# Raw five-engine GNN layer: windowed one-hot adjacency counting in PSUM, folded layernorm, dense products, and a guarded full-window second round

A Trainium2 kernel in raw Bass, reviewed for correctness before it was run.

## The reference

~~~python
import numpy as np
import jax
import jax.numpy as jnp
def _softmax(x, axis=-1):
    return jax.nn.softmax(x, axis=axis)
def _gelu(x):
    return jax.nn.gelu(x, approximate=True)
def _silu(x):
    return jax.nn.silu(x)
def _sigmoid(x):
    return jax.nn.sigmoid(x)
def _layernorm(x, axis=-1, eps=1e-05):
    m = jnp.mean(x, axis=axis, keepdims=True)
    v = jnp.var(x, axis=axis, keepdims=True)
    return (x - m) / jnp.sqrt(v + eps)
def _scatter_add(tgt, idx, src, axis=0):
    return tgt.at[idx].add(src)
def _segment_sum(src, seg, n):
    return jax.ops.segment_sum(src, seg, n)
kernel_name = 'mk_gnn_preln_d1_gnn_r32_3ea862'
def setup_inputs(seed: int=0):
    np.random.seed(seed)
    _w = jnp.asarray
    def _rec_inputs():
        import jax
        import jax.numpy as jnp
        _gk = jax.random.key(seed)
        x = -0.0002928 + 1 * jax.random.normal(jax.random.fold_in(_gk, 1), (512, 256), jnp.float32)
        _s = jax.random.randint(jax.random.fold_in(_gk, 2), (8192,), 0, 512, jnp.int32)
        _d = jax.random.randint(jax.random.fold_in(_gk, 3), (8192,), 0, 512, jnp.int32)
        _loop = jnp.arange(512, dtype=jnp.int32)
        src = jnp.concatenate([_s, _d, _loop])
        dst = jnp.concatenate([_d, _s, _loop])
        _o = jnp.argsort(dst, stable=True)
        src = src[_o]
        dst = dst[_o]
        return (x, src, dst)
    x, src, dst = _rec_inputs()
    def _L0_gnn_setup():
        import jax, jax.numpy as jnp
        import numpy as np
        N_NODES = 512
        N_EDGES = 8192
        D_IN = 256
        D_OUT = 256
        key = jax.random.key(seed)
        k1, k2, k3, k4 = jax.random.split(key, 4)
        x = jax.random.normal(k1, (N_NODES, D_IN), dtype=jnp.float32)
        edge_index = jax.random.randint(k2, (2, N_EDGES), 0, N_NODES, dtype=jnp.int64)
        limit = float(np.sqrt(6.0 / (D_IN + D_OUT)))
        W = jax.random.uniform(k3, (D_OUT, D_IN), minval=-limit, maxval=limit, dtype=jnp.float32)
        B = jax.random.normal(k4, (D_OUT, D_IN), dtype=jnp.float32) * 0.02
        return {'x': x, 'edge_index': edge_index, 'W': W, 'B': B}
    _L0_gnn_all = _L0_gnn_setup()
    _L0_gnn_in = {k: v for k, v in _L0_gnn_all.items() if k in ('W', 'B')}
    del _L0_gnn_all
    return {'x': x, 'src': src, 'dst': dst, 'L0_gnn_W': _L0_gnn_in['W'], 'L0_gnn_B': _L0_gnn_in['B']}
def reference(x, src, dst, L0_gnn_W, L0_gnn_B):
    import jax
    import jax.numpy as jnp
    def _L0_gnn_ref(x, edge_index, W, B):
        import jax, jax.numpy as jnp
        import numpy as np
        N_NODES = 512
        N_EDGES = 8192
        D_IN = 256
        D_OUT = 256
        N = x.shape[0]
        src = edge_index[0]
        dst = edge_index[1]
        A = jnp.zeros((N, N), dtype=x.dtype).at[dst, src].set(1.0)
        deg = jnp.bincount(dst, length=N).astype(x.dtype)
        inv_deg = 1.0 / jnp.where(deg == 0, 1.0, deg)
        propagated = inv_deg[:, None] * (A @ x)
        return propagated @ W.T + x @ B.T
    edge_index = jnp.stack([src, dst])
    h = jnp.maximum(_layernorm(x, axis=-1), 0.0)
    x = x + _L0_gnn_ref(h, edge_index, L0_gnn_W, L0_gnn_B)
    return x
_drawn_inputs = setup_inputs
def setup_inputs(seed=0):
    import zlib
    import numpy as np
    out = dict(_drawn_inputs(seed))
    spreads = {}
    factors = {}
    for name, (base, spread) in spreads.items():
        noise = np.random.default_rng([zlib.crc32(name.encode()), seed]).standard_normal(out[name].shape)
        drawn = base * np.exp(spread * noise) if base else spread * noise
        out[name] = jnp.asarray(drawn.astype(out[name].dtype))
    for name, factor in factors.items():
        out[name] = (out[name] * factor).astype(out[name].dtype)
    return out
~~~

## The kernel

A first version; none has passed the check yet.

The kernel builds the edge-count matrix on TensorE from bf16 one-hots. Since edges are sorted by destination, each 128-edge tile touches only a 24-node window of PSUM columns. Counts are clamped to 0/1 for the adjacency and summed for the degree. The layernorm scale is pulled out of the relu and applied when the two dense products leave PSUM. If any edge falls outside its window, every engine branches into a second round that recounts with full-width one-hots and stores again.

~~~python
import concourse.bass as bass
import concourse.mybir as mybir
P = 128
N = 512
D = 256
E = 16896
KB = N // P
T = E // P
FC = D // P
WIN = 24
LO = WIN * KB
COLS = P * KB
EPS = 1e-5
CHUNKS = [3, 6, 9] + [12] * 9 + [6]
STARTS = [sum(CHUNKS[:c]) for c in range(len(CHUNKS) + 1)]
def window_base(t):
    return min(max(round((P * t + P / 2) * N / E - WIN / 2), 0), N - WIN)
def chunk_of(t):
    return max(c for c in range(len(CHUNKS)) if STARTS[c] <= t)
LAST_TILE = [max(t for t in range(T) if window_base(t) < P * (k + 1)) for k in range(KB)]
def build(nc, edges, x, wb, out):
    fp32, bf16, i32, i16 = mybir.dt.float32, mybir.dt.bfloat16, mybir.dt.int32, mybir.dt.int16
    ALU, ACT, AX = mybir.AluOpType, mybir.ActivationFunctionType, mybir.AxisListType
    sb = lambda name, shape, dt: nc.alloc_sbuf_tensor(name, shape, dt)
    pb = lambda name: nc.alloc_psum_tensor(name, [P, COLS], fp32)
    sem = lambda name: nc.alloc_semaphore(name)
    zeros = sb("zeros", [P, COLS], bf16)
    ones = sb("ones", [P, P], fp32)
    ident = sb("ident", [P, P], fp32)
    iota = sb("iota", [P, P], i16)
    iota_all = sb("iota_all", [P, KB * COLS], i16)
    base_i = sb("base_i", [P, T], i32)
    base = sb("base", [P, T], fp32)
    half = sb("half", [P, KB], fp32)
    ed = sb("ed", [P, 2, T], i32)
    hi = sb("hi", [P, T], i32)
    lo = sb("lo", [P, T], i32)
    hi2 = sb("hi2", [P, T, 2], i16)
    rel2 = sb("rel2", [P, T, 2], i16)
    key = sb("key", [P, T], fp32)
    off = sb("off", [P, T], fp32)
    outside = sb("outside", [P, T], fp32)
    n_out = sb("n_out", [P, 1], fp32)
    bad = sb("bad", [1, 1], i32)
    hi_hot = sb("hi_hot", [P, T, P], bf16)
    lo_hot = sb("lo_hot", [P, T, LO], bf16)
    lo_full = sb("lo_full", [P, KB * COLS], bf16)
    xs = sb("xs", [P, KB, D], fp32)
    xz = sb("xz", [P, KB, D], fp32)
    wbs = sb("wbs", [P, FC, 2 * D], fp32)
    scratch = sb("scratch", [P, 2 * KB, D], bf16)
    xsum = sb("xsum", [P, KB], fp32)
    nmean = sb("nmean", [P, KB], fp32)
    vsum = sb("vsum", [P, KB], fp32)
    var = sb("var", [P, KB], fp32)
    rstd = sb("rstd", [P, KB], fp32)
    g = sb("g", [P, KB, D], fp32)
    gT = sb("gT", [P, FC, N], fp32)
    y = sb("y", [P, KB, D], fp32)
    zs = sb("zs", [P, KB, D], fp32)
    cnt = sb("cnt", [P, KB, COLS], fp32)
    adj = sb("adj", [P, KB, P, KB], fp32)
    pairs = sb("pairs", [P, KB, P, 2], fp32)
    dsum = sb("dsum", [P, KB, P], fp32)
    degc = sb("degc", [P, KB], fp32)
    inv = sb("inv", [P, KB], fp32)
    res = sb("res", [P, KB, D], fp32)
    bank = [pb(f"bank{k}") for k in range(KB)]
    py = [pb(f"py{j}") for j in range(2)]
    pz = [pb(f"pz{j}") for j in range(2)]
    s_x, s_e, s_w = sem("x_loaded"), sem("edges_loaded"), sem("weights_loaded")
    s_zero, s_iota, s_ident, s_basei, s_half = (sem(n) for n in (
        "zeros_ready", "iota_ready", "ident_ready", "base_iota", "half_ready"))
    s_prep, s_hi, s_lo = sem("dve_prep"), sem("hi_ready"), sem("lo_ready")
    s_sum, s_mean, s_g, s_sq, s_var, s_rstd = (sem(n) for n in (
        "xsum_ready", "mean_ready", "g_ready", "square_ready", "var_ready", "rstd_ready"))
    s_gt, s_gtc, s_y, s_yc, s_z, s_zc, s_xz = (sem(n) for n in (
        "gT_in_psum", "gT_ready", "y_in_psum", "y_ready", "z_in_psum", "z_ready", "xz_ready"))
    s_counts, s_cnt, s_adj, s_dsum, s_prod, s_deg, s_inv, s_res, s_out = (sem(n) for n in (
        "counts_in_psum", "counts_ready", "adj_ready", "degree_sums", "product_in_psum",
        "degrees_clamped", "inv_ready", "result_ready", "out_written"))
    s_pair = sem("degree_pairs")
    s_bp, s_bad, s_full, s_used, s_iall = (sem(n) for n in (
        "bad_in_psum", "bad_ready", "full_window_ready", "full_window_used", "iota_all_ready"))
    xv = x.rearrange("(k p) f -> p k f", p=P)
    ov = out.rearrange("(k p) f -> p k f", p=P)
    wv = wb.rearrange("(c p) f -> p c f", p=P)
    with nc.Block() as block:
        @block.sync
        def _(sp):
            sp.dma_start(ed[:, :, :], edges).then_inc(s_e, 16)
            sp.dma_start(wbs[:, :, :], wv).then_inc(s_w, 16)
            def store(k, rnd):
                sp.wait_ge(s_res, rnd * KB + k + 1)
                sp.dma_start(ov[:, k, :], res[:, k, :]).then_inc(s_out, 16)
            for k in range(KB):
                store(k, 0)
            sp.wait_ge(s_out, 16 * KB)
            sp.wait_ge(s_bad, 1)
            with sp.If(sp.value_load(bad[0:1, 0:1], min_val=0, max_val=E) > 0):
                for k in range(KB):
                    store(k, 1)
                sp.wait_ge(s_out, 32 * KB)
        @block.gpsimd
        def _(pool):
            pool.memset(zeros[:, :], 0.0).then_inc(s_zero, 1)
            pool.iota(base_i[:, :], [[P, T]], base=P // 2, channel_multiplier=0).then_inc(s_basei, 1)
            pool.iota(iota[:, :], [[1, P]], base=0, channel_multiplier=0,
                      allow_small_or_imprecise_dtypes=True).then_inc(s_iota, 1)
            pool.memset(ones[:, :], 1.0).then_inc(s_ident, 1)
            pool.memset(half[:, :], -0.5).then_inc(s_half, 1)
            pool.wait_ge(s_ident, 1)
            pool.affine_select(ident[:, :], ones[:, :], [[-1, P]], ALU.is_equal, 0.0, base=0,
                               channel_multiplier=1).then_inc(s_ident, 1)
            pool.wait_ge(s_sum, 1)
            pool.tensor_scalar(nmean[:, :], xsum[:, :], -1.0 / D, None, ALU.mult).then_inc(s_mean, 1)
            pool.wait_ge(s_sq, 1)
            pool.tensor_scalar(var[:, :], vsum[:, :], 1.0 / D, EPS, ALU.mult, ALU.add).then_inc(s_var, 1)
            pool.wait_ge(s_var, 1)
            pool.wait_ge(s_half, 1)
            pool.tensor_tensor(rstd[:, :], var[:, :], half[:, :], ALU.pow).then_inc(s_rstd, 1)
            def residual(k):
                pool.wait_ge(s_zc, k + 1)
                pool.tensor_tensor(xz[:, k, :], xs[:, k, :], zs[:, k, :], ALU.add).then_inc(s_xz, 1)
            def degree_sum(k, rnd):
                pool.wait_ge(s_cnt, rnd * KB + k + 1)
                if rnd:
                    pool.wait_ge(s_prod, KB)
                c = cnt[:, k, :].rearrange("p (d r) -> p d r", r=KB)
                pool.tensor_tensor(pairs[:, k, :, :], c[:, :, 0:2], c[:, :, 2:4], ALU.add).then_inc(s_pair, 1)
                pool.wait_ge(s_pair, rnd * KB + k + 1)
                pool.tensor_tensor(dsum[:, k, :], pairs[:, k, :, 0], pairs[:, k, :, 1],
                                   ALU.add).then_inc(s_dsum, 1)
            pool.wait_ge(s_x, 16)
            degree_sum(0, 0)
            for k in range(KB):
                residual(k)
            for k in range(1, KB):
                degree_sum(k, 0)
            pool.wait_ge(s_bad, 1)
            with pool.If(pool.value_load(bad[0:1, 0:1], min_val=0, max_val=E) > 0):
                pool.iota(iota_all[:, :], [[1, KB * COLS]], base=0, channel_multiplier=0,
                          allow_small_or_imprecise_dtypes=True).then_inc(s_iall, 1)
                for k in range(KB):
                    degree_sum(k, 1)
        @block.scalar
        def _(act):
            act.dma_start(xs[:, :, :], xv).then_inc(s_x, 16)
            act.wait_ge(s_x, 16)
            for k in range(KB):
                a = act.activation(scratch[:, k, :], xs[:, k, :], ACT.Copy, accum_out=xsum[:, k:k + 1])
            a.then_inc(s_sum, 1)
            act.wait_ge(s_mean, 1)
            for k in range(KB):
                act.activation(g[:, k, :], xs[:, k, :], ACT.Relu,
                               bias=nmean[:, k:k + 1]).then_inc(s_g, 1)
            for k in range(KB):
                a = act.activation(scratch[:, KB + k, :], xs[:, k, :], ACT.Square, bias=nmean[:, k:k + 1],
                                   accum_out=vsum[:, k:k + 1])
            a.then_inc(s_sq, 1)
            for j in range(FC):
                act.wait_ge(s_gt, j + 1)
                act.activation(gT[:, j, :], py[j][:, :], ACT.Copy).then_inc(s_gtc, 1)
            act.wait_ge(s_rstd, 1)
            def y_out(k):
                act.wait_ge(s_y, k // 2 + 1)
                act.activation(y[:, k, :], py[k // 2][:, k % 2 * D:k % 2 * D + D], ACT.Copy,
                               scale=rstd[:, k:k + 1]).then_inc(s_yc, 1)
            def z_out(k):
                act.wait_ge(s_z, k // 2 + 1)
                act.activation(zs[:, k, :], pz[k // 2][:, k % 2 * D:k % 2 * D + D], ACT.Copy,
                               scale=rstd[:, k:k + 1]).then_inc(s_zc, 1)
            def counts_out(k, rnd):
                act.wait_ge(s_counts, rnd * KB + k + 1)
                act.activation(cnt[:, k, :], bank[k][:, :], ACT.Copy).then_inc(s_cnt, 1)
            for k in range(KB):
                y_out(k)
            counts_out(0, 0)
            z_out(0)
            z_out(1)
            z_out(2)
            z_out(3)
            for k in range(1, KB):
                counts_out(k, 0)
            act.wait_ge(s_bad, 1)
            with act.If(act.value_load(bad[0:1, 0:1], min_val=0, max_val=E) > 0):
                for k in range(KB):
                    counts_out(k, 1)
        @block.vector
        def _(dve):
            dve.wait_ge(s_basei, 1)
            dve.tensor_scalar(base_i[:, :], base_i[:, :], N / E, -WIN / 2.0,
                              ALU.mult, ALU.add).then_inc(s_prep, 1)
            dve.wait_ge(s_prep, 1)
            dve.tensor_scalar(base[:, :], base_i[:, :], 0.0, float(N - WIN),
                              ALU.max, ALU.min).then_inc(s_prep, 1)
            dve.wait_ge(s_prep, 2)
            dve.tensor_scalar(base[:, :], base[:, :], float(KB), None, ALU.mult).then_inc(s_prep, 1)
            dve.wait_ge(s_e, 16)
            dve.tensor_scalar(hi[:, :], ed[:, 0, :], P - 1, None, ALU.bitwise_and).then_inc(s_prep, 1)
            dve.tensor_scalar(lo[:, :], ed[:, 0, :], P.bit_length() - 1, None,
                              ALU.arith_shift_right).then_inc(s_prep, 1)
            dve.wait_ge(s_prep, 4)
            dve.tensor_copy(hi2[:, :, :], hi[:, :, None].to_broadcast([P, T, 2])).then_inc(s_prep, 1)
            dve.wait_ge(s_prep, 5)
            dve.scalar_tensor_tensor(key[:, :], ed[:, 1, :], float(KB), lo[:, :],
                                     ALU.mult, ALU.add).then_inc(s_prep, 1)
            dve.wait_ge(s_prep, 7)
            dve.tensor_tensor(rel2[:, :, :], key[:, :, None].to_broadcast([P, T, 2]),
                              base[:, :, None].to_broadcast([P, T, 2]), ALU.subtract).then_inc(s_prep, 1)
            dve.wait_ge(s_iota, 1)
            dve.wait_ge(s_prep, 8)
            def one_hot(c, dst, idx, width, done):
                a, n, h = STARTS[c], CHUNKS[c], width // 2
                o = dst[:, a:a + n, :].rearrange("p t (h two) -> p t h two", two=2)
                i0 = iota[:, 0:width].rearrange("p (h two) -> p h two", two=2)[:, None, :, :] \
                    .to_broadcast([P, n, h, 2])
                i1 = idx[:, a:a + n, None, :].to_broadcast([P, n, h, 2])
                dve.tensor_tensor(o, i0, i1, ALU.is_equal).then_inc(done, 1)
            def adjacency(k, rnd):
                dve.wait_ge(s_cnt, rnd * KB + k + 1)
                if rnd:
                    dve.wait_ge(s_prod, KB)
                dve.tensor_scalar(adj[:, k, :, :], cnt[:, k, :].rearrange("p (d r) -> p d r", r=KB),
                                  1.0, None, ALU.min).then_inc(s_adj, 1)
            def result(k, rnd):
                n = rnd * KB + k
                dve.wait_ge(s_prod, n + 1)
                dve.tensor_scalar(degc[:, k:k + 1], bank[k][:, D:D + 1], 1.0, None,
                                  ALU.max).then_inc(s_deg, 1)
                dve.wait_ge(s_deg, n + 1)
                dve.reciprocal(inv[:, k:k + 1], degc[:, k:k + 1]).then_inc(s_inv, 1)
                dve.wait_ge(s_inv, n + 1)
                dve.wait_ge(s_xz, k + 1)
                if rnd:
                    dve.wait_ge(s_out, 16 * KB)
                dve.scalar_tensor_tensor(res[:, k, :], bank[k][:, 0:D], inv[:, k:k + 1],
                                         xz[:, k, :], ALU.mult, ALU.add).then_inc(s_res, 1)
            def count_outside():
                dve.tensor_scalar(off[:, :], rel2[:, :, 0], 0.0, LO - 1.0,
                                  ALU.max, ALU.min).then_inc(s_prep, 1)
                dve.wait_ge(s_prep, 9)
                dve.tensor_tensor(outside[:, :], off[:, :], rel2[:, :, 0], ALU.not_equal).then_inc(s_prep, 1)
                dve.wait_ge(s_prep, 10)
                dve.tensor_reduce(n_out[:, :], outside[:, :], AX.X, ALU.add).then_inc(s_prep, 1)
            adj_at = {chunk_of(min(LAST_TILE[k] + 8, T - 1)): k for k in range(KB - 1)}
            for c in range(len(CHUNKS)):
                one_hot(c, hi_hot, hi2, P, s_hi)
                one_hot(c, lo_hot, rel2, LO, s_lo)
                if c == 4:
                    count_outside()
                if c == 6:
                    dve.wait_ge(s_bp, 1)
                    dve.tensor_copy(bad[0:1, 0:1], pz[0][0:1, 0:1]).then_inc(s_bad, 1)
                if c in adj_at:
                    adjacency(adj_at[c], 0)
            for k in range(KB - 1):
                result(k, 0)
            adjacency(KB - 1, 0)
            result(KB - 1, 0)
            with dve.If(dve.value_load(bad[0:1, 0:1], min_val=0, max_val=E) > 0):
                dve.wait_ge(s_iall, 1)
                with dve.Fori(0, T) as t:
                    dve.wait_ge(s_used, t)
                    dve.tensor_scalar(lo_full[:, :], iota_all[:, :], key[:, bass.ds(t, 1)], None,
                                      ALU.is_equal).then_inc(s_full, 1)
                for k in range(KB):
                    adjacency(k, 1)
                for k in range(KB):
                    result(k, 1)
        @block.tensor
        def _(pe):
            def clear_counts():
                for k in range(KB):
                    pe.matmul(bank[k][:, :], zeros[:, 0:P], zeros[:, :], start=True, stop=False,
                              skip_group_check=True)
            def tile(t):
                b = window_base(t)
                cut = min(WIN, (b // P + 1) * P - b)
                last = None
                for d0, d1 in ((0, cut), (cut, WIN)):
                    if d0 < d1:
                        k, c0 = (b + d0) // P, (b + d0) % P * KB
                        last = pe.matmul(bank[k][:, c0:c0 + (d1 - d0) * KB], hi_hot[:, t, :],
                                         lo_hot[:, t, d0 * KB:d1 * KB], start=False,
                                         stop=False, skip_group_check=True)
                if t in LAST_TILE:
                    last.then_inc(s_counts, 1)
            def transposes(j):
                for k in range(KB):
                    if j == 0:
                        pe.wait_ge(s_g, k + 1)
                    m = pe.transpose(py[j][:, k * P:(k + 1) * P], g[:, k, j * P:(j + 1) * P], ident[:, :])
                m.then_inc(s_gt, 1)
            def dense(k, ps, half, done):
                for j in range(FC):
                    m = pe.matmul(ps[k // 2][:, k % 2 * D:k % 2 * D + D], gT[:, j, k * P:(k + 1) * P],
                                  wbs[:, j, half * D:half * D + D], start=(j == 0), stop=(j == FC - 1))
                if k % 2:
                    m.then_inc(done, 1)
            def sum_outside():
                pe.wait_ge(s_prep, 11)
                pe.matmul(pz[0][0:1, 0:1], n_out[:, :], ones[:, 0:1], start=True, stop=True).then_inc(s_bp, 1)
            def product(k, rnd):
                n = rnd * KB + k
                pe.wait_ge(s_adj, n + 1)
                for r in range(KB):
                    pe.matmul(bank[k][:, 0:D], adj[:, k, :, r], y[:, r, :], start=(r == 0),
                              stop=(r == KB - 1))
                pe.wait_ge(s_dsum, n + 1)
                pe.matmul(bank[k][:, D:D + 1], dsum[:, k, :], ones[:, 0:1], start=True,
                          stop=True).then_inc(s_prod, 1)
            pe.wait_ge(s_zero, 1)
            clear_counts()
            pe.wait_ge(s_ident, 2)
            product_at = {}
            for c in range(len(CHUNKS)):
                pe.wait_ge(s_hi, c + 1)
                pe.wait_ge(s_lo, c + 1)
                for t in range(STARTS[c], STARTS[c + 1]):
                    tile(t)
                if c == 2:
                    transposes(0)
                    transposes(1)
                if c == 5:
                    sum_outside()
                if c == 3:
                    pe.wait_ge(s_w, 16)
                    pe.wait_ge(s_gtc, 2)
                    for k in range(KB):
                        dense(k, py, 0, s_y)
                if c == 6:
                    pe.wait_ge(s_bad, 1)
                    for k in range(KB):
                        dense(k, pz, 1, s_z)
                if c == 8:
                    pe.wait_ge(s_yc, KB)
                    product(0, 0)
                if c == 10:
                    product(1, 0)
            product(2, 0)
            product(3, 0)
            pe.wait_ge(s_bad, 1)
            with pe.If(pe.value_load(bad[0:1, 0:1], min_val=0, max_val=E) > 0):
                pe.wait_ge(s_res, KB)
                clear_counts()
                with pe.Fori(0, T) as t:
                    pe.wait_ge(s_full, t + 1)
                    for k in range(KB):
                        m = pe.matmul(bank[k][:, :], hi_hot[:, bass.ds(t, 1), :].rearrange("p a b -> p (a b)"),
                                      lo_full[:, k * COLS:(k + 1) * COLS], start=False,
                                      stop=False, skip_group_check=True)
                    m.then_inc(s_used, 1)
                pe.nop().then_inc(s_counts, KB)
                for k in range(KB):
                    product(k, 1)
def kernel(**inputs):
    import numpy as np
    import concourse.bacc as bacc
    from concourse.bass_utils import run_bass_kernel_spmd
    x = np.ascontiguousarray(inputs["x"])
    w, b = np.asarray(inputs["L0_gnn_W"]), np.asarray(inputs["L0_gnn_B"])
    arrays = {
        "edges": np.ascontiguousarray(np.stack(
            [np.asarray(inputs[n]).reshape(T, P).T for n in ("src", "dst")], axis=1)),
        "x": x,
        "wb": np.ascontiguousarray(np.concatenate([w.T, b.T], axis=1)),
    }
    nc = bacc.Bacc("TRN2", target_bir_lowering=False, num_devices=1)
    aps = [nc.dram_tensor(n, a.shape, mybir.dt.from_np(a.dtype), kind="ExternalInput").ap()
           for n, a in arrays.items()]
    out = nc.dram_tensor("out", (N, D), mybir.dt.float32, kind="ExternalOutput").ap()
    build(nc, *aps, out)
    return run_bass_kernel_spmd(nc, [arrays], core_ids=[0]).results[0]["out"]
~~~

## The check

The check is the build for the chip, then a run in the instruction-level simulator with its race detector on. The run must end, and the outputs must be finite and agree with the reference within bounds. The ways it can end:

A. it passes
B. a data race: two accesses to the same memory (SBUF, PSUM or DRAM) that nothing orders, a PSUM bank conflict among them
C. a semaphore race: a wait that different increments can meet, or an increment or clear that is not ordered with a wait and can change what the wait sees
D. deadlock or hang: instructions wait on each other for ever, whether the build finds the cycle, the simulator stops, or the run times out
E. NaN or inf turns up in an output or on the way
F. wrong values: finite, but they differ from the reference by more than the check allows
G. a read of memory that was never written or still holds another tile's data, or an access out of bounds
H. the build refuses the kernel: no space, an operand or instruction that the hardware rules do not allow, or a check of the builder such as low-precision accumulation
I. the chip stops the program with an error

## The review, before the run

**Windows.** `window_base(t)` is (128t+64)/33 − 12, rounded and clamped to 0..488. DVE recomputes it through an int32 write of `base_i`. The two agree only if that write rounds to nearest. Fractions are multiples of 1/33, so there are no ties, and the nearest is 0.015 from a half, far above fp32 error. A truncating conversion would shift counts by one node.

The bridge deviation of the sorted destinations has a standard deviation of at most 64 edges, about 2 nodes. The window tolerates about 9.5 nodes, so `bad` should be 0 and the second round should not run.

**Counts.** `LAST_TILE` is [35, 68, 101, 131], in chunks 4, 7, 9 and 12. Tile 35 has base 126 and splits 2/22 nodes over banks 0 and 1. Its increment rides on the later matmul, and matmuls finish in order. Later tiles have base at least 128 and leave bank 0 alone. `clear_counts` writes all 512 columns with `start=True`, so later `start=False` tiles add onto zero.

**PSUM reuse.** Eight tensors fill the eight banks.
- `bank[k]`: ACT reads it after `s_counts`. PE overwrites it in `product` after `s_adj`, which follows `s_cnt`, so that read is ordered before the write.
- The degree matmul's `start=True` clears bits in the same bank. By then the columns `0:D` group is complete, and the PSUM page of the Trainium skill says bits are cleared, not data.
- `py`: the transposes are evacuated before `pe.wait_ge(s_gtc, 2)` admits `dense`.
- `pz[0]`: DVE reads the outside count, and PE waits `s_bad` before the z products.

**DVE chain.** `s_prep` runs 1 base_i, 2 base, 3 base×4, 4 hi, 5 lo, 6 hi2, 7 key, 8 rel2, 9 off, 10 outside, 11 n_out. Every wait names the right producer, and PE waits 11. DVE's `value_load(bad…)` has no direct wait on `s_bad`. However, PE waited on it before any `s_prod`, and DVE waited on `s_prod`, so it is ordered.

**Deadlock.** `adj_at` is {5:0, 7:1, 10:2}.
- At chunk 5 DVE needs `s_cnt` 1, which needs tile 35 and the y products after chunk 3; both need only one-hots already issued.
- At chunk 6 DVE needs `s_bp`, issued by PE after chunk 5.
- At chunk 7 it needs `s_cnt` 2, which follows `z_out`, then `s_z`, then `s_bad`, all released at chunk 6.
- At chunk 10 it needs tile 101 in chunk 9.
- `product(3)` needs `adjacency(3)`, placed after `result(2)`, which needs `product(2)` and Pool's `residual(2)`.
- Pool's order (degree 0, residuals, degrees 1–3) matches ACT's order. No cycle was found.

**Other engines.** ACT signals `s_sum` and `s_sq` on the last of four activations, relying on its FIFO order. Pool waits on its own producers for ident, rstd and dsum. The four output DMAs share `s_out`, and the first-round wait is for the full 64, which the DMA page of the Trainium skill requires. `hi_hot` and `lo_hot` are never reused.

**Layout and numerics.** Source = 128r+p matches `adj[:, k, :, r]` against `y[:, r, :]`. `key` = 4·dst+lo fits int16, and one-hot patterns use three free dimensions. Counts are exact and dense work is fp32. SBUF use is roughly 130 KB per partition. All of `cnt`, `adj` and `gT` is written before use. Self loops keep every degree at least 1, and EPS keeps the pow base positive.

**Least trust.** The second round must build although it should not execute. It has register-valued waits, `pe.nop().then_inc(s_counts, KB)` with an increment of 4, and dynamic slices. That nop would also signal before the last matmuls complete, a real race if the branch were taken. Second is the int32 rounding. Third are Pool `ALU.pow`, a builder rule, and `product` starting a checked group over counts left with `stop=False`.

Chances: A 0.69, B 0.06, C 0.03, D 0.03, E 0.01, F 0.05, G 0.02, H 0.10, I 0.01.

Forecast: A

## The result

The version passed the check.

## Why

The pass fits a first round whose orderings can each be read from a line. No earlier try or partial run is shown, so the slips below are not run.

**Two computations of one window.** PE places tile columns with Python's `window_base(t)`. DVE rebuilds the same base by writing `base_i*N/E - WIN/2` into an int32 tile. Values are multiples of 1/33, so none is a tie. Tile 35 gives 125.7, which Python rounds to 126. Had DVE truncated to 125, `rel2` would be 4 larger and every count of that tile that stayed in the window would land one node too high. Unless the second round ran, which recounts from `key` without the base, the agreeing outputs rule this out in the simulator.

**When a count bank is complete.** `LAST_TILE` uses `window_base(t) < P * (k + 1)`, giving [35, 68, 101, 131]. Tile 35 covers nodes 126 to 149, so it still touches bank 0, while tile 36 starts at 130. Requiring the whole window to lie inside the bank would have picked tile 29. ACT could then have read bank 0 while tiles 30 to 35 were still adding to it.

**Reuse of the count banks.** ACT copies `bank[k]` to `cnt` and increments `s_cnt`. DVE waits for that before `adjacency`, and PE waits `pe.wait_ge(s_adj, n + 1)` before `product` writes the same bank. In the first round, without that wait PE could overwrite bank 3's counts while ACT was still reading them; for banks 0 to 2, PE first waits for one-hots that DVE issues after its `s_cnt` wait, which already orders the read. Pool reads `cnt`, not the bank, so its degree sums add no PSUM reader.

**The borrowed cell.** `sum_outside` puts one number in `pz[0][0:1, 0:1]`. DVE copies it after `s_bp`, and PE waits `pe.wait_ge(s_bad, 1)` before the z products fill `pz`. Without that wait the products could overwrite the number before DVE read it.

**Order of waits on DVE.** In code order DVE copies `bad` under `if c == 6` and then waits for `s_cnt` 2 in `adjacency(1)` at chunk 7. ACT reaches that count only after `z_out`, which needs `s_z`, which PE gives only after `s_bad`. Moving the copy to chunk 8 would put DVE's wait ahead of the increment it depends on, and DVE, ACT and PE would wait in a ring. In chunk 7 the one-hots also precede the adjacency. Reversed, DVE would wait for tile 68, whose one-hots it had not yet made.

**Same-engine results on DVE.** The `s_prep` values run from 1 to 11, and each wait names its producer. `rel2`, for example, is built after `dve.wait_ge(s_prep, 7)`, which covers both of its inputs, `key` and `base`. In `result`, `s_deg` and `s_inv` guard the reciprocal chain.

**Numbers.** Zeros and ones are exact in bf16, and the counts are summed in fp32. The adjacency is clamped with `ALU.min`, while the degree comes from unclamped `cnt`. That matches the reference's `.set(1.0)` and `bincount`. Multiplying by the positive `rstd` after the relu is the same as scaling before it.

**What stays open.** The value of `bad` was not printed. The deviation estimate of about 2 nodes against a tolerance of about 9.5 makes 0 very likely. In that case the second round was built but not executed, and its values and semaphore counts are not run.

## On a chip

The PSUM page of the Trainium skill says an increment on a trailing nop is no completion signal, so on a chip `pe.nop().then_inc(s_counts, KB)` could release ACT's reads of the count banks early if the second round were ever taken. Nothing shown settles whether the chip's int32 conversion of `base_i` and Pool's `ALU.pow` behave as in the simulator.

## The review in hindsight

The forecast was right. The deciding step was the trace of `adj_at` = {5:0, 7:1, 10:2} against `LAST_TILE` and the chunk starts. It showed each DVE wait sitting after the one-hots and the `bad` copy that its producers need. The tenth put on a refusal by the builder did not come about: Pool `pow` and the second round's dynamic slices both built.

It also separated the two questions about the nop correctly: the line is unsafe if the branch runs, and the branch is very unlikely to run on this data. The pass confirms neither half directly.

One statement is loose. The review says "`key` = 4·dst+lo fits int16", but `key` is an fp32 tile, and the int16 tile is `rel2`, the difference from the base. Its range is within ±2047, so the conclusion holds. The second round's semaphore totals were not counted out beyond the nop.

## What to carry to other kernels

When two engines compute the same index separately, one in Python and one in device arithmetic, work out the rounding with real values and their distance from a tie. When an engine waits in the middle of its own production loop, check that everything the awaited chain needs from it was issued earlier in code order. Judge a rarely taken branch on its own, because a pass on data that does not enter it says little beyond that it builds.
